# Steady-state reordering of the score matmuls on the tensor engine and of score masking and max negation on the vector engine

A Trainium2 kernel in raw Bass, reviewed for correctness before it was run.

## The reference

~~~python
import numpy as np
import jax
import jax.numpy as jnp
def _softmax(x, axis=-1):
    return jax.nn.softmax(x, axis=axis)
def _gelu(x):
    return jax.nn.gelu(x, approximate=True)
def _silu(x):
    return jax.nn.silu(x)
def _sigmoid(x):
    return jax.nn.sigmoid(x)
def _layernorm(x, axis=-1, eps=1e-05):
    m = jnp.mean(x, axis=axis, keepdims=True)
    v = jnp.var(x, axis=axis, keepdims=True)
    return (x - m) / jnp.sqrt(v + eps)
def _scatter_add(tgt, idx, src, axis=0):
    return tgt.at[idx].add(src)
def _segment_sum(src, seg, n):
    return jax.ops.segment_sum(src, seg, n)
kernel_name = 'mk_prb_d1_jaxref_r8_b9cc6a'
def setup_inputs(seed: int=0):
    np.random.seed(seed)
    _w = jnp.asarray
    def _L0_attn_setup():
        import jax, jax.numpy as jnp
        import numpy as np
        DIN = 128
        DOUT = 128
        key = jax.random.key(seed)
        kx, kq, kk, kv = jax.random.split(key, 4)
        B, T = (4, 256)
        x = jax.random.normal(kx, (B, T, DIN), dtype=jnp.float32)
        s = 1.0 / np.sqrt(DIN)
        Wq = jax.random.uniform(kq, (DOUT, DIN), minval=-s, maxval=s, dtype=jnp.float32)
        Wk = jax.random.uniform(kk, (DOUT, DIN), minval=-s, maxval=s, dtype=jnp.float32)
        Wv = jax.random.uniform(kv, (DOUT, DIN), minval=-s, maxval=s, dtype=jnp.float32)
        return {'x': x, 'Wq': Wq, 'Wk': Wk, 'Wv': Wv}
    _L0_attn_in = _L0_attn_setup()
    def _L0_ffn_setup():
        import jax, jax.numpy as jnp
        import numpy as np
        key = jax.random.key(seed)
        k1, k2, k3 = jax.random.split(key, 3)
        B, S, D, E, H = (4, 256, 128, 8, 128)
        x = jax.random.normal(k1, (B, S, D), dtype=jnp.float32)
        Wg = jax.random.normal(k2, (D, E), dtype=jnp.float32) / np.sqrt(D)
        We = jax.random.normal(k3, (E, D, H), dtype=jnp.float32) / np.sqrt(D)
        be = jnp.zeros((E, H), dtype=jnp.float32)
        return {'x': x, 'Wg': Wg, 'We': We, 'be': be}
    _L0_ffn_in = _L0_ffn_setup()
    _d = {'L0_attn_x': _L0_attn_in['x'], 'L0_attn_Wq': _L0_attn_in['Wq'], 'L0_attn_Wk': _L0_attn_in['Wk'], 'L0_attn_Wv': _L0_attn_in['Wv'], 'L0_ffn_Wg': _L0_ffn_in['Wg'], 'L0_ffn_We': _L0_ffn_in['We'], 'L0_ffn_be': _L0_ffn_in['be']}
    _x0 = _d['L0_attn_x']
    _d['L0_attn_x'] = jax.random.normal(jax.random.fold_in(jax.random.key(seed), 1), (8, 512, 128), dtype=_x0.dtype)
    del _x0
    return _d
def reference(L0_attn_x, L0_attn_Wq, L0_attn_Wk, L0_attn_Wv, L0_ffn_Wg, L0_ffn_We, L0_ffn_be):
    def _L0_attn_ref(x, Wq, Wk, Wv):
        import jax, jax.numpy as jnp
        import numpy as np
        DIN = 128
        DOUT = 128
        B, T, _ = x.shape
        q = jnp.einsum('btd,ed->bte', x, Wq)
        k = jnp.einsum('btd,ed->bte', x, Wk)
        v = jnp.einsum('btd,ed->bte', x, Wv)
        attn = jnp.einsum('bqe,bke->bqk', q, k)
        mask = jnp.tril(jnp.ones((T, T), dtype=attn.dtype))
        attn = attn * mask
        attn = jax.nn.softmax(attn / jnp.sqrt(jnp.asarray(T, attn.dtype)), axis=-1)
        return jnp.einsum('bqk,bke->bqe', attn, v)
    def _L0_ffn_ref(x, Wg, We, be):
        import jax, jax.numpy as jnp
        import numpy as np
        B, S, D = x.shape
        E = Wg.shape[1]
        T = B * S
        xf = x.reshape(T, D)
        gates = jax.nn.softmax(xf @ Wg, axis=-1)
        top_g, top_i = jax.lax.top_k(gates, 2)
        top_g = top_g / jnp.sum(top_g, axis=-1, keepdims=True)
        tok = jnp.arange(T)
        dispatch = jnp.zeros((E, T), dtype=gates.dtype)
        for i in range(2):
            dispatch = dispatch.at[top_i[:, i], tok].add(top_g[:, i])
        y = jnp.einsum('td,edh->eth', xf, We) + be[:, None, :]
        out = jnp.einsum('et,eth->th', dispatch, y)
        return out.reshape(B, S, -1)
    x = L0_attn_x
    xn = _layernorm(x, axis=-1)
    x = x + _L0_attn_ref(xn, L0_attn_Wq, L0_attn_Wk, L0_attn_Wv) + _L0_ffn_ref(xn, L0_ffn_Wg, L0_ffn_We, L0_ffn_be)
    return x
_drawn_inputs = setup_inputs
def setup_inputs(seed=0):
    import zlib
    import numpy as np
    out = dict(_drawn_inputs(seed))
    spreads = {'L0_ffn_be': (0.0, 0.1)}
    factors = {'L0_attn_Wq': 8.0, 'L0_attn_Wk': 8.0, 'L0_attn_Wv': 2.834}
    for name, (base, spread) in spreads.items():
        noise = np.random.default_rng([zlib.crc32(name.encode()), seed]).standard_normal(out[name].shape)
        drawn = base * np.exp(spread * noise) if base else spread * noise
        out[name] = jnp.asarray(drawn.astype(out[name].dtype))
    for name, factor in factors.items():
        out[name] = (out[name] * factor).astype(out[name].dtype)
    return out
~~~

## The kernel before

This version passed the check below.

Parts that the change does not touch are left out, as marked.

~~~python
from contextlib import ExitStack
import concourse.bass as bass
from concourse import mybir
F32 = mybir.dt.float32
F32R = mybir.dt.float32r
U32 = mybir.dt.uint32
ALU = mybir.AluOpType
ACT = mybir.ActivationFunctionType
AX_X = mybir.AxisListType.X
P = 128
EPS = 1e-5
RING = 4
SCORE_BANKS = 3
WARM = (5, 4, 14)
LOW = -3.0e38
COLS = {"C": 2 * P + 8, "A": 4 * P, "B": 3 * P}
OFF = {"C": 0, "A": COLS["C"], "B": COLS["C"] + COLS["A"]}
Y_AT, G_AT = P, 2 * P
FIRST_GROUPS = """C0@0 U@0 C1@0 C2@0 C3@0 SV@0 A0@0 B0@0 X@1 A1@0 B1@0 C0@1 U@1 C1@1 C2@1 A2@0""".split()
GROUPS = "C3 B2- B3- A3- SV DT- A0 B0 X+ A1 B1 C0+ U+ C1+ C2+ A2".split()
LAST_GROUPS = """B2@-2 C3@-1 B3@-2 A3@-2 SV@-1 DT@-2 A0@-1 B0@-1 A1@-1 B1@-1 A2@-1 B2@-1 B3@-1 A3@-1 DT@-1""".split()
ROWS = 32
G_ROW = 3
# ... lines 24 to 34 left out
def build(nc, x, w_attention, w_stacked, be, shapes, out):
    B, T, D = x.shape
    E = be.shape[0]
    NT = T // P
    assert D == P and NT == 4 and E == 8
    SCALE = float(T) ** -0.5
    NW = E * P + P + E
    x_v = x.rearrange("b (t p) d -> b p t d", p=P)
    out_v = out.rearrange("b (t p) d -> b p t d", p=P)
    with ExitStack() as ctx:
        def sb(name, shape, dt=F32):
            return ctx.enter_context(nc.sbuf_tensor(name, shape, dt))
        def ps(name):
            return ctx.enter_context(nc.psum_tensor(name, [P, 512], F32))
        def sem(name):
            return ctx.enter_context(nc.semaphore(name))
# ... lines 51 to 97 left out
        S = {n: sem(n) for n in names.split()}
# ... lines 99 to 119 left out
        @block.sync
        def _(sp):
            sp.dma_start(x_all[:, 0:NT * P].rearrange("p (t d) -> p t d", d=P), x_v[0]).then_inc(S["x0"], 16)
            sp.dma_start(w_f[:], w_stacked).then_inc(S["w_moe"], 16)
            sp.dma_start(x_all[:, NT * P:2 * NT * P].rearrange("p (t d) -> p t d", d=P), x_v[1]).then_inc(S["x1"], 16)
            for b in range(2, B):
                sp.dma_start(x_all[:, b * NT * P:(b + 1) * NT * P].rearrange("p (t d) -> p t d", d=P),
                             x_v[b]).then_inc(S["x_rest"], 16)
            def store(b):
                sp.wait_ge(S["fin_done"], b * NT + NT)
                sp.dma_start(out_v[b], o_s[:, b % 2, :, :]).then_inc(S[f"stored{b % 2}"], 16)
            for b in range(B - 1):
                store(b)
            b, t = B - 1, NT - 1
            sp.wait_ge(S["fin_done"], b * NT + t)
            sp.dma_start(out_v[b][:, 0:t, :], o_s[:, b % 2, 0:t, :]).then_inc(S[f"stored{b % 2}"], 16)
            sp.wait_ge(S["fin_done"], b * NT + NT)
            sp.dma_start(out_v[b][:, t, :], o_s[:, b % 2, t, :]).then_inc(S["stored_last"], 16)
            sp.wait_ge(S["stored_last"], 16)
            for i in range(2):
                sp.wait_ge(S[f"stored{i}"], 16 * (B // 2))
        @block.tensor
        def _(pe):
            def ring_free(g, b):
                n = place[g, b] - RING
                if n < 0:
                    return
                prev, b = sequence[n]
                if prev == "X":
                    pe.wait_ge(S["xl_ready"], b + 1)
                elif prev in ("U", "SV", "DT"):
                    pe.wait_ge(S[{"U": "ul_ready", "SV": "sv_rows_ready", "DT": "dt_ready"}[prev]], b + 1)
                else:
                    pe.wait_ge(S[{"C": "c_used", "A": "a_used", "B": "mix_ready"}[prev[0]]], NT * b + int(prev[1]) + 1)
            def three(dst, hi, lo, w_h, w_l, lo_ready=None):
                nc.tensor.matmul(dst, hi, w_h, start=True, stop=False)
                nc.tensor.matmul(dst, hi, w_l, start=False, stop=False)
                if lo_ready:
                    pe.wait_ge(*lo_ready)
                return nc.tensor.matmul(dst, lo, w_h, start=False, stop=True)
            def wide(b, k, t):
                ring_free(f"{k}{t}", b)
                if t == 0 and k == "C":
                    pe.wait_ge(S["xh_ready"], b + 1)
                    if b == 0:
                        pe.wait_ge(S["wcl_ready"], 1)
                if t == 0 and k in "AB" and b == 0:
                    pe.wait_ge(S["wla_ready" if k == "A" else "wlb_ready"], 1)
                c = slice(OFF[k], OFF[k] + COLS[k])
                r = slice(t * P, (t + 1) * P)
                three(bank(f"{k}{t}", b)[:, 0:COLS[k]], xT_hi[:, b % 2, r], xT_lo[:, b % 2, r], w_hi[:, c], w_lo[:, c],
                      (S["xl_ready"], b + 1) if t == 0 and k == "C" else None).then_inc(S["wide_done"], 1)
            def scores(b, t):
                if t == 0:
                    pe.wait_ge(S["uh_ready"], b + 1)
                if b * NT + t >= SCORE_BANKS:
                    pe.wait_ge(S["pt_ready"], b * NT + t + 1 - SCORE_BANKS)
                r, n = slice(t * P, (t + 1) * P), (t + 1) * P
                three(score_bank(b, t)[:, 0:n], uT_hi[:, b % 2, r], uT_lo[:, b % 2, r], xT_hi[:, b % 2, 0:n],
                      xT_lo[:, b % 2, 0:n], (S["ul_ready"], b + 1) if t == 0 else None).then_inc(S["scores_done"], 1)
            def transpose_probs(b, t):
                pe.wait_ge(S["exp_done"], b * NT + t + 1)
                for j in range(t + 1):
                    c = slice(j * P, (j + 1) * P)
                    last = nc.tensor.transpose(score_bank(b, t)[:, c], prob[:, t, c], ident[:])
                last.then_inc(S["pt_done"], 1)
            def attend(b, t):
                pe.wait_ge(S["pt_ready"], b * NT + t + 1)
                if t == 0:
                    pe.wait_ge(S["c_used"], b * NT + NT)
                    if b == 0:
                        pe.wait_ge(S["be_ready"], 1)
                    if b > 0:
                        pe.wait_ge(S["fin_done"], b * NT)
                for j in range(t + 1):
                    last = nc.tensor.matmul(attb[:, t * P:(t + 1) * P], probT[:, b % 2, t, j * P:(j + 1) * P],
                                            c_s[:, b % 2, j, 0:P], start=(t == 0), stop=False, skip_group_check=True)
                last.then_inc(S["pv_done"], 1)
            def transpose_x(b):
                ring_free("X", b)
                pe.wait_ge(S["xn_ready"], b + 1)
                for t in range(NT):
                    last = nc.tensor.transpose(bank("X", b)[:, t * P:(t + 1) * P], xn[:, t, :], ident[:])
                last.then_inc(S["xt_done"], 1)
            def project_u(b):
                ring_free("U", b)
                pe.wait_ge(S["xh_ready"], b + 1)
                dst = bank("U", b)[:, :]
                nc.tensor.matmul(dst, a_hi[:], xT_hi[:, b % 2, :], start=True, stop=False)
                nc.tensor.matmul(dst, a_lo[:], xT_hi[:, b % 2, :], start=False, stop=False)
                pe.wait_ge(S["xl_ready"], b + 1)
                nc.tensor.matmul(dst, a_hi[:], xT_lo[:, b % 2, :], start=False, stop=True).then_inc(S["u_done"], 1)
            def value_sums(b):
                ring_free("SV", b)
                pe.wait_ge(S["c_used"], b * NT + NT)
                for m in range(1, NT):
                    last = nc.tensor.matmul(bank("SV", b)[:, 0:P], suffix[:, m, :], c_s[:, b % 2, m, 0:P],
                                            start=(m == 1), stop=(m == NT - 1))
                last.then_inc(S["sv_done"], 1)
            def transpose_rows(b):
                ring_free("DT", b)
                pe.wait_ge(S["rows_ready"], b + 1)
                nc.tensor.transpose(bank("DT", b)[:, 0:P], lhs_rows[:].bitcast(F32), ident[:]).then_inc(S["dt_done"], 1)
            def bias(b):
                pe.wait_ge(S["sv_rows_ready"], b + 1)
                pe.wait_ge(S["dt_ready"], b + 1)
                nc.tensor.matmul(attb[:], lhsT_rows[:], rhs_rows[:].rearrange("p t h -> p (t h)"),
                                 start=False, stop=True, skip_group_check=True).then_inc(S["bias_done"], 1)
            def keep_warm(count):
                for _ in range(count):
                    nc.tensor.matmul(score[1][:, 0:P], ident[:], ident[:], start=True, stop=True)
            def expert_biases(b):
                pe.wait_ge(S["w_const"], 32)
                nc.tensor.matmul(attb[:, 0:P], shapes_s[0:E, 0:P], be_s[:], start=True, stop=True).then_inc(S["be_done"], 1)
            pe.wait_ge(S["ident_ready"], 1)
            keep_warm(WARM[0])
            pe.wait_ge(S["w_att"], 16)
            nc.tensor.matmul(score[0][:, 0:P], wqk_s[:, 0:P], wqk_s[:, P:2 * P], start=True, stop=True).then_inc(S["a_done"], 1)
            keep_warm(WARM[1])
            for t in (2, 3, 0, 1):
                done, count = [("xn_ready", 1), ("xn0_dve_ready", 3), ("xn0_dve_ready", 1), ("xn0_dve_ready", 2)][t]
                pe.wait_ge(S[done], count)
                last = nc.tensor.transpose((bank("X", 0) if t < 2 else late_x)[:, (t % 2) * P:(t % 2 + 1) * P], xn[:, t, :],
                                           ident[:])
                if t in (1, 3):
                    last.then_inc(S["xt_done" if t == 1 else "xt_late_done"], 1)
            pe.wait_ge(S["a_ready"], 1)
            expert_biases(0)
            wide(0, "C", 0)
            project_u(0)
            wide(0, "C", 1)
            wide(0, "C", 2)
            wide(0, "C", 3)
            scores(0, 0)
            value_sums(0)
            transpose_probs(0, 0)
            scores(0, 1)
            scores(0, 2)
            wide(0, "A", 0)
            wide(0, "B", 0)
            attend(0, 0)
            transpose_x(1)
            wide(0, "A", 1)
            scores(0, 3)
            wide(0, "B", 1)
            wide(1, "C", 0)
            project_u(1)
            transpose_probs(0, 1)
            wide(1, "C", 1)
            wide(1, "C", 2)
            wide(0, "A", 2)
            for n in range(1, B - 1):
                wide(n, "C", 3)
                wide(n - 1, "B", 2)
                wide(n - 1, "B", 3)
                attend(n - 1, 1)
                scores(n, 0)
                transpose_probs(n - 1, 2)
                wide(n - 1, "A", 3)
                transpose_probs(n - 1, 3)
                value_sums(n)
                attend(n - 1, 2)
                scores(n, 1)
                transpose_rows(n - 1)
                attend(n - 1, 3)
                bias(n - 1)
                wide(n, "A", 0)
                wide(n, "B", 0)
                scores(n, 2)
                transpose_x(n + 1)
                transpose_probs(n, 0)
                wide(n, "A", 1)
                wide(n, "B", 1)
                attend(n, 0)
                transpose_probs(n, 1)
                wide(n + 1, "C", 0)
                project_u(n + 1)
                scores(n, 3)
                wide(n + 1, "C", 1)
                wide(n + 1, "C", 2)
                wide(n, "A", 2)
            wide(B - 2, "B", 2)
            wide(B - 1, "C", 3)
            wide(B - 2, "B", 3)
            attend(B - 2, 1)
            transpose_probs(B - 2, 2)
            wide(B - 2, "A", 3)
            scores(B - 1, 0)
            transpose_probs(B - 2, 3)
            scores(B - 1, 1)
            value_sums(B - 1)
            attend(B - 2, 2)
            transpose_rows(B - 2)
            attend(B - 2, 3)
            bias(B - 2)
            wide(B - 1, "A", 0)
            transpose_probs(B - 1, 0)
            wide(B - 1, "B", 0)
            scores(B - 1, 2)
            wide(B - 1, "A", 1)
            wide(B - 1, "B", 1)
            scores(B - 1, 3)
            wide(B - 1, "A", 2)
            wide(B - 1, "B", 2)
            wide(B - 1, "B", 3)
            transpose_probs(B - 1, 1)
            wide(B - 1, "A", 3)
            attend(B - 1, 0)
            transpose_probs(B - 1, 2)
            transpose_probs(B - 1, 3)
            attend(B - 1, 1)
            attend(B - 1, 2)
            attend(B - 1, 3)
            transpose_rows(B - 1)
            bias(B - 1)
        @block.vector
        def _(dve):
            chain = Chain(dve, S["dve_chain"])
            def normal_stats(b, t):
                if t == 0 and b > 0:
                    dve.wait_ge(S["x1" if b == 1 else "x_rest"], 16 if b == 1 else 16 * (B - 2))
                nc.vector.bn_stats(stats[:, t, :], tile_ap(b, t)).then_inc(S["stats_ready"], 1)
            def normal_finish(b):
                dve.wait_ge(S["stats_ready"], b * NT + NT)
                for t in range(NT):
                    last = nc.vector.bn_aggr(mv[:, t, :], stats[:, t, :])
                chain.step(last)
                if b > 0:
                    dve.wait_ge(S["rstd_ready"], b)
                nc.vector.tensor_scalar_add(veps[:], mv[:, :, 1], EPS).then_inc(S["veps_ready"], 1)
                nc.vector.tensor_scalar(nmean[:], mv[:, :, 0], -1.0, None, ALU.mult).then_inc(S["nmean_ready"], 1)
            def split_lo(dst, src, hi, done):
                nc.vector.tensor_tensor(dst, src, hi.bitcast(F32), ALU.subtract).then_inc(done, 1)
            cnt = {}
            def gate_max(b):
                dve.wait_ge(S["c_used"], b * NT + NT)
                if b == 0:
                    dve.wait_ge(S["low_ready"], 1)
                for t in range(NT):
                    last = nc.vector.max(top8[:, t, 0:E], c_s[:, b % 2, t, G_AT:G_AT + E])
                cnt["top", b] = chain.mark(last)
            def gate_drop(b):
                chain.need(cnt["top", b])
                for t in range(NT):
                    last = nc.vector.match_replace(kept[:, t, :], top8[:, t, 2:2 + E], c_s[:, b % 2, t, G_AT:G_AT + E + 2], LOW)
                cnt["kept", b] = chain.mark(last)
            def gate_below(b):
                chain.need(cnt["kept", b])
                if b > 0:
                    dve.wait_ge(S["gexp_ready"], b)
                nc.vector.tensor_tensor(below[:], kept[:, :, 0:E], top8[:, :, 0:1].to_broadcast([P, NT, E]),
                                        ALU.subtract).then_inc(S["below_ready"], 1)
            def gate_sum(b):
                dve.wait_ge(S["gexp_ready"], b + 1)
                cnt["gsum", b] = chain.mark(nc.vector.tensor_reduce(gsum[:], gexp[:], AX_X, ALU.add))
            def gate_rec(b):
                chain.need(cnt["gsum", b])
                cnt["grec", b] = chain.mark(nc.vector.reciprocal(grec[:], gsum[:]))
            def gate_out(b):
                chain.need(cnt["grec", b])
                if b > 1:
                    dve.wait_ge(S["rows_ready"], b - 1)
                    dve.wait_ge(S["a_used"], (b - 1) * NT)
                    dve.wait_ge(S["mix_ready"], (b - 1) * NT)
                    dve.wait_ge(S["y7_ready"], b - 1)
                nc.vector.tensor_tensor(gate[:, b % 2, :, :], gexp[:], grec[:].unsqueeze(2).to_broadcast([P, NT, E]),
                                        ALU.mult).then_inc(S["gate_ready"], 1)
            def mix_b(b, t, i):
                if i == 0:
                    dve.wait_ge(S["wide_done"], wide_count("B", b, t))
                    if t == 0:
                        dve.wait_ge(S["gate_ready"], b + 1)
                    if b > 0:
                        dve.wait_ge(S["ffn_ready"], (b - 1) * NT + t + 1)
                else:
                    chain.need(cnt["mix", b, t, i - 1])
                before = tile_ap(b, t) if i == 0 else mix[:, t, i - 1, :]
                ins = nc.vector.scalar_tensor_tensor(mix[:, t, i, :], bank(f"B{t}", b)[:, i * P:(i + 1) * P],
                                                     gate[:, b % 2, t, 4 + i:5 + i], before, ALU.mult, ALU.add)
                if i < 2:
                    cnt["mix", b, t, i] = chain.mark(ins)
                else:
                    ins.then_inc(S["mix_ready"], 1)
            def mask_scores(b, t):
                dve.wait_ge(S["scores_done"], b * NT + t + 1)
                if t == 0 and b > 1:
                    dve.wait_ge(S["exp_done"], (b - 1) * NT)
                    dve.wait_ge(S["em_done"], b - 1)
                n = (t + 1) * P
                cnt["maxed", b, t] = chain.mark(nc.vector.tensor_tensor_reduce(
                    score_bank(b, t)[:, 0:n], score_bank(b, t)[:, 0:n], causal[:, (NT - 1 - t) * P:], SCALE,
                    0.0 if t < NT - 1 else -3e38, ALU.mult, ALU.max, accum_out=mx[:, b % 2, t:t + 1]))
            def negate_max(b, t):
                chain.need(cnt["maxed", b, t])
                nc.vector.tensor_scalar(nmx[:, b % 2, t:t + 1], mx[:, b % 2, t:t + 1], -1.0, None, ALU.mult
                                        ).then_inc(S["nmx_ready"], 1)
            def softmax_sum(b):
                dve.wait_ge(S["exp_done"], b * NT + NT)
                dve.wait_ge(S["em_done"], b + 1)
                if b > 1:
                    dve.wait_ge(S["rows_ready"], b - 1)
                cnt["tot0", b] = chain.mark(nc.vector.tensor_tensor(tot[:, b % 2, :], em[:, b % 2, :], masked_keys[:],
                                                                    ALU.mult))
            def softmax_tot(b):
                chain.need(cnt["tot0", b])
                nc.vector.tensor_tensor(tot[:, b % 2, :], tot[:, b % 2, :], rs[:, b % 2, :], ALU.add).then_inc(S["tot_ready"], 1)
            def softmax_rec(b):
                dve.wait_ge(S["tot_ready"], b + 1)
                nc.vector.reciprocal(rinv[:, b % 2, :], tot[:, b % 2, :]).then_inc(S["rinv_ready"], 1)
            def finish_tile(b, t):
                if t == 0:
                    dve.wait_ge(S["bias_done"], b + 1)
                    dve.wait_ge(S["rinv_ready"], b + 1)
                    if b > 1:
                        dve.wait_ge(S[f"stored{b % 2}"], b // 2 * 16)
                dve.wait_ge(S["ffn_ready"], b * NT + t + 1)
                nc.vector.scalar_tensor_tensor(o_s[:, b % 2, t, :], attb[:, t * P:(t + 1) * P], rinv[:, b % 2, t:t + 1],
                                               ffn[:, b % 2, t, :], ALU.mult, ALU.add).then_inc(S["fin_done"], 1)
            def sv_rows(b, t):
                if t == 0:
                    dve.wait_ge(S["svh_ready"], b + 1)
                    if b > 0:
                        dve.wait_ge(S["bias_done"], b)
                r = slice(t * ROWS, t * ROWS + G_ROW)
                ins = nc.vector.scalar_tensor_tensor(rhs_rows[r, t, :], sv_hi[r, :].bitcast(F32), shapes_s[r, P:P + 1],
                                                     bank("SV", b)[r, 0:P], ALU.mult, ALU.add)
                if t == NT - 2:
                    ins.then_inc(S["sv_rows_ready"], 1)
            def u_lo(b):
                dve.wait_ge(S["uh_ready"], b + 1)
                split_lo(uT_lo[:, b % 2, :], bank("U", b)[:], uT_hi[:, b % 2, :], S["ul_ready"])
            def x_lo(b):
                dve.wait_ge(S["xh_ready"], b + 1)
                split_lo(xT_lo[:, b % 2, :], bank("X", b)[:], xT_hi[:, b % 2, :], S["xl_ready"])
            def weights_lo(b):
                dve.wait_ge(S["wa_ready"], 1)
                split_lo(w_lo[:, a_cols], w_f[:, a_cols], w_hi[:, a_cols], S["wla_ready"])
            def bias_rhs(b):
                dve.wait_ge(S["beh_ready"], 1)
                dve.wait_ge(S["consts_ready"], 1)
                for t in range(NT):
                    r = slice(t * ROWS, (t + 1) * ROWS)
                    last = nc.vector.scalar_tensor_tensor(rhs_rows[r, t, :], sv_hi[r, :].bitcast(F32),
                                                          shapes_s[r, P:P + 1], attb[r, 0:P], ALU.mult, ALU.add)
                last.then_inc(S["be_ready"], 1)
            dve.wait_ge(S["x0"], 16)
            for t in range(NT):
                normal_stats(0, t)
            normal_finish(0)
            dve.wait_ge(S["wc_ready"], 1)
            split_lo(w_lo[:, c_cols], w_f[:, c_cols], w_hi[:, c_cols], S["wcl_ready"])
            dve.wait_ge(S["rstd0_ready"], 1)
            for t in (2, 3, 1):
                nc.vector.tensor_scalar(xn[:, t, :], tile_ap(0, t), mv[:, t, 0:1], rstd[:, t:t + 1], ALU.subtract,
                                        ALU.mult).then_inc(S["xn0_dve_ready"], 1)
            dve.wait_ge(S["ah_ready"], 1)
            split_lo(a_lo[:], score[0][:, 0:P], a_hi[:], S["a_ready"])
            early, late = slice(0, 2 * P), slice(2 * P, NT * P)
            dve.wait_ge(S["xh_late_ready"], 1)
            nc.vector.tensor_tensor(xT_lo[:, 0, late], late_x[:, early], xT_hi[:, 0, late].bitcast(F32), ALU.subtract)
            dve.wait_ge(S["xh_ready"], 1)
            split_lo(xT_lo[:, 0, early], bank("X", 0)[:, early], xT_hi[:, 0, early], S["xl_ready"])
            normal_stats(1, 0)
            normal_stats(1, 1)
            normal_stats(1, 2)
            normal_stats(1, 3)
            bias_rhs(0)
            u_lo(0)
            normal_finish(1)
            mask_scores(0, 0)
            negate_max(0, 0)
            gate_max(0)
            gate_drop(0)
            gate_below(0)
            weights_lo(0)
            gate_sum(0)
            sv_rows(0, 0)
            gate_rec(0)
            sv_rows(0, 1)
            gate_out(0)
            sv_rows(0, 2)
            mix_b(0, 0, 0)
            mask_scores(0, 1)
            negate_max(0, 1)
            mix_b(0, 0, 1)
            mix_b(0, 0, 2)
            x_lo(1)
            for n in range(1, B - 1):
                mask_scores(n - 1, 2)
                mix_b(n - 1, 1, 0)
                normal_stats(n + 1, 0)
                mix_b(n - 1, 1, 1)
                negate_max(n - 1, 2)
                mix_b(n - 1, 1, 2)
                normal_stats(n + 1, 1)
                normal_stats(n + 1, 2)
                u_lo(n)
                mask_scores(n - 1, 3)
                mix_b(n - 1, 2, 0)
                negate_max(n - 1, 3)
                mix_b(n - 1, 2, 1)
                normal_stats(n + 1, 3)
                gate_max(n)
                mix_b(n - 1, 3, 0)
                gate_drop(n)
                gate_below(n)
                softmax_sum(n - 1)
                mix_b(n - 1, 2, 2)
                softmax_tot(n - 1)
                normal_finish(n + 1)
                mix_b(n - 1, 3, 1)
                gate_sum(n)
                mix_b(n - 1, 3, 2)
                mask_scores(n, 0)
                softmax_rec(n - 1)
                negate_max(n, 0)
                gate_rec(n)
                mask_scores(n, 1)
                negate_max(n, 1)
                finish_tile(n - 1, 0)
                gate_out(n)
                sv_rows(n, 0)
                sv_rows(n, 1)
                sv_rows(n, 2)
                mix_b(n, 0, 0)
                finish_tile(n - 1, 1)
                mix_b(n, 0, 1)
                finish_tile(n - 1, 2)
                mix_b(n, 0, 2)
                finish_tile(n - 1, 3)
                x_lo(n + 1)
            mix_b(B - 2, 1, 0)
            mix_b(B - 2, 1, 1)
            mask_scores(B - 2, 2)
            mix_b(B - 2, 1, 2)
            negate_max(B - 2, 2)
            u_lo(B - 1)
            mask_scores(B - 2, 3)
            mix_b(B - 2, 2, 0)
            negate_max(B - 2, 3)
            gate_max(B - 1)
            gate_drop(B - 1)
            gate_below(B - 1)
            softmax_sum(B - 2)
            mix_b(B - 2, 2, 1)
            mix_b(B - 2, 2, 2)
            softmax_tot(B - 2)
            mask_scores(B - 1, 0)
            negate_max(B - 1, 0)
            mask_scores(B - 1, 1)
            softmax_rec(B - 2)
            mix_b(B - 2, 3, 0)
            mix_b(B - 2, 3, 1)
            gate_sum(B - 1)
            gate_rec(B - 1)
            mix_b(B - 2, 3, 2)
            negate_max(B - 1, 1)
            finish_tile(B - 2, 0)
            gate_out(B - 1)
            sv_rows(B - 1, 0)
            sv_rows(B - 1, 1)
            sv_rows(B - 1, 2)
            mix_b(B - 1, 0, 0)
            finish_tile(B - 2, 1)
            finish_tile(B - 2, 2)
            mix_b(B - 1, 0, 1)
            finish_tile(B - 2, 3)
            mix_b(B - 1, 1, 0)
            mix_b(B - 1, 0, 2)
            mask_scores(B - 1, 2)
            mix_b(B - 1, 2, 0)
            negate_max(B - 1, 2)
            mix_b(B - 1, 1, 1)
            mix_b(B - 1, 1, 2)
            mask_scores(B - 1, 3)
            negate_max(B - 1, 3)
            mix_b(B - 1, 3, 0)
            mix_b(B - 1, 2, 1)
            softmax_sum(B - 1)
            mix_b(B - 1, 2, 2)
            softmax_tot(B - 1)
            softmax_rec(B - 1)
            mix_b(B - 1, 3, 1)
            mix_b(B - 1, 3, 2)
            finish_tile(B - 1, 0)
            finish_tile(B - 1, 1)
            finish_tile(B - 1, 2)
            finish_tile(B - 1, 3)
        @block.scalar
        def _(act):
            act.dma_start(wqk_s[:], w_attention).then_inc(S["w_att"], 16)
            act.dma_start(be_s[:], be).then_inc(S["w_const"], 16)
            act.dma_start(shapes_s[:], shapes).then_inc(S["w_const"], 16)
            def normalize(b):
                act.wait_ge(S["rstd_ready"], b + 1)
                if b > 0:
                    act.wait_ge(S["xt_done"], b)
                for t in range(NT if b > 0 else 1):
                    last = nc.scalar.activation(xn[:, t, :], tile_ap(b, t), ACT.Identity, bias=nmr[:, t:t + 1],
                                                scale=rstd[:, t:t + 1])
                last.then_inc(S["xn_ready"], 1)
            def c_copy(b, t):
                act.wait_ge(S["wide_done"], wide_count("C", b, t))
                if t == 0 and b > 1:
                    act.wait_ge(S["pv_done"], (b - 1) * NT)
                    act.wait_ge(S["sv_done"], b - 1)
                    act.wait_ge(S["y7_ready"], b - 1)
                nc.scalar.copy(c_s[:, b % 2, t, 0:COLS["C"]], bank(f"C{t}", b)[:, 0:COLS["C"]]).then_inc(S["c_used"], 1)
            def gate_exp(b):
                act.wait_ge(S["below_ready"], b + 1)
                if b > 0:
                    act.wait_ge(S["gate_ready"], b)
                nc.scalar.activation(gexp[:], below[:], ACT.Exp).then_inc(S["gexp_ready"], 1)
            def scale_experts(b, t):
                if t == 0:
                    act.wait_ge(S["gate_ready"], b + 1)
                if b > 0:
                    act.wait_ge(S["ffn_ready"], (b - 1) * NT + t + 1)
                act.wait_ge(S["wide_done"], wide_count("A", b, t))
                for e in range(4):
                    last = nc.scalar.mul(ysc[:, t, e, :], bank(f"A{t}", b)[:, e * P:(e + 1) * P], gate[:, b % 2, t, e:e + 1])
                last.then_inc(S["a_used"], 1)
            def softmax_exp(b, t):
                act.wait_ge(S["nmx_ready"], b * NT + t + 1)
                if b > 0:
                    act.wait_ge(S["pt_done"], (b - 1) * NT + t + 1)
                if t == 0 and b > 1:
                    act.wait_ge(S["tot_ready"], b - 1)
                n = (t + 1) * P
                nc.scalar.activation(prob[:, t, 0:n], score_bank(b, t)[:, 0:n], ACT.Exp, bias=nmx[:, b % 2, t:t + 1],
                                     scale=1.0, accum_out=rs[:, b % 2, t:t + 1]).then_inc(S["exp_done"], 1)
            def masked_exp(b):
                act.wait_ge(S["nmx_ready"], b * NT + NT - 1)
                if b > 1:
                    act.wait_ge(S["rows_ready"], b - 1)
                nc.scalar.activation(em[:, b % 2, 0:NT - 1], nmx[:, b % 2, 0:NT - 1], ACT.Exp).then_inc(S["em_done"], 1)
            def probs_copy(b, t):
                act.wait_ge(S["pt_done"], b * NT + t + 1)
                if t == 0 and b > 1:
                    act.wait_ge(S["pv_done"], (b - 1) * NT)
                n = (t + 1) * P
                nc.scalar.copy(probT[:, b % 2, t, 0:n], score_bank(b, t)[:, 0:n]).then_inc(S["pt_ready"], 1)
            def u_hi(b):
                act.wait_ge(S["u_done"], b + 1)
                nc.scalar.copy(uT_hi[:, b % 2, :], bank("U", b)[:]).then_inc(S["uh_ready"], 1)
            def x_hi(b):
                act.wait_ge(S["xt_done"], b + 1)
                if b > 1:
                    act.wait_ge(S["wide_done"], max(wide_count(k, b - 2, NT - 1) for k in "ABC"))
                    act.wait_ge(S["scores_done"], (b - 1) * NT)
                nc.scalar.copy(xT_hi[:, b % 2, :], bank("X", b)[:]).then_inc(S["xh_ready"], 1)
            def biases_hi(b):
                act.wait_ge(S["be_done"], 1)
                nc.scalar.copy(sv_hi[:], attb[:, 0:P]).then_inc(S["beh_ready"], 1)
            def sv_high(b):
                act.wait_ge(S["sv_done"], b + 1)
                if b == 0:
                    act.wait_ge(S["be_ready"], 1)
                if b > 0:
                    act.wait_ge(S["sv_rows_ready"], b)
                nc.scalar.copy(sv_hi[:], bank("SV", b)[:, 0:P]).then_inc(S["svh_ready"], 1)
            def rows_copy(b):
                act.wait_ge(S["dt_done"], b + 1)
                if b > 0:
                    act.wait_ge(S["bias_done"], b)
                nc.scalar.copy(lhsT_rows[:], bank("DT", b)[:, 0:P]).then_inc(S["dt_ready"], 1)
            act.wait_ge(S["ones_ready"], 1)
            nc.scalar.activation(warm[:], ones[:, 0, 0, 0:1], ACT.Exp)
            act.wait_ge(S["w_moe"], 16)
            nc.scalar.copy(w_hi[:, c_cols], w_f[:, c_cols]).then_inc(S["wc_ready"], 1)
            act.wait_ge(S["a_done"], 1)
            nc.scalar.copy(a_hi[:], score[0][:, 0:P]).then_inc(S["ah_ready"], 1)
            nc.scalar.copy(w_hi[:, b_cols], w_f[:, b_cols]).then_inc(S["wb_ready"], 1)
            normalize(0)
            early, late = slice(0, 2 * P), slice(2 * P, NT * P)
            act.wait_ge(S["xt_late_done"], 1)
            nc.scalar.copy(xT_hi[:, 0, late], late_x[:, early]).then_inc(S["xh_late_ready"], 1)
            act.wait_ge(S["xt_done"], 1)
            nc.scalar.copy(xT_hi[:, 0, early], bank("X", 0)[:, early]).then_inc(S["xh_ready"], 1)
            nc.scalar.copy(w_hi[:, a_cols], w_f[:, a_cols]).then_inc(S["wa_ready"], 1)
# ... lines 700 to 873 left out
_INS = ['L0_attn_x', 'L0_attn_Wq', 'L0_attn_Wk', 'L0_attn_Wv', 'L0_ffn_Wg', 'L0_ffn_We', 'L0_ffn_be']
_OUT = ((8, 512, 128), 'float32')
def kernel(**inputs):
# ... lines 877 to 892 left out
    for k, a in arrays.items():
        args.append(nc.dram_tensor(k, a.shape, _mybir.dt.from_np(a.dtype), kind="ExternalInput").ap())
    shape, dtype = _OUT
    o = nc.dram_tensor("out_0_dram", shape, _mybir.dt.from_np(_np.dtype(dtype)), kind="ExternalOutput").ap()
# ... lines 897 to 899 left out
~~~

## The change

The change retunes the software pipeline for the middle batches. On the tensor engine, `scores(n, 0)` is issued before `attend(n - 1, 1)`, and `scores(n, 1)` moves behind `bias(n - 1)`, so the previous batch's attention rows close sooner and `finish_tile` can start earlier. On the vector engine, masking and max negation for tile 1 are placed after `sv_rows(n, 2)`, to match the later arrival of those scores. Semaphores, banks and arithmetic are meant to stay as they were.

~~~diff
--- before.py
+++ after.py
@@ -271,19 +271,19 @@
             for n in range(1, B - 1):
                 wide(n, "C", 3)
                 wide(n - 1, "B", 2)
                 wide(n - 1, "B", 3)
+                scores(n, 0)
                 attend(n - 1, 1)
-                scores(n, 0)
                 transpose_probs(n - 1, 2)
                 wide(n - 1, "A", 3)
                 transpose_probs(n - 1, 3)
                 value_sums(n)
                 attend(n - 1, 2)
-                scores(n, 1)
                 transpose_rows(n - 1)
                 attend(n - 1, 3)
                 bias(n - 1)
+                scores(n, 1)
                 wide(n, "A", 0)
                 wide(n, "B", 0)
                 scores(n, 2)
                 transpose_x(n + 1)
@@ -540,8 +540,10 @@
                 gate_out(n)
                 sv_rows(n, 0)
                 sv_rows(n, 1)
                 sv_rows(n, 2)
+                mask_scores(n, 1)
+                negate_max(n, 1)
                 mix_b(n, 0, 0)
                 finish_tile(n - 1, 1)
                 mix_b(n, 0, 1)
                 finish_tile(n - 1, 2)
~~~

## The check

The check is the build for the chip, then a run in the instruction-level simulator with its race detector on. The run must end, and the outputs must be finite and agree with the reference within bounds. The ways it can end:

A. it passes
B. a data race: two accesses to the same memory (SBUF, PSUM or DRAM) that nothing orders, a PSUM bank conflict among them
C. a semaphore race: a wait that different increments can meet, or an increment or clear that is not ordered with a wait and can change what the wait sees
D. deadlock or hang: instructions wait on each other for ever, whether the build finds the cycle, the simulator stops, or the run times out
E. NaN or inf turns up in an output or on the way
F. wrong values: finite, but they differ from the reference by more than the check allows
G. a read of memory that was never written or still holds another tile's data, or an access out of bounds
H. the build refuses the kernel: no space, an operand or instruction that the hardware rules do not allow, or a check of the builder such as low-precision accumulation
I. the chip stops the program with an error

## The review, before the run

**Tensor-engine moves.** `scores(n, 0)` waits for `pt_ready` >= 4n-2, exactly what `attend(n - 1, 1)` waits for. It also needs `uh_ready` and `ul_ready`, and `u_lo(n)` on the vector engine does not depend on that attend. Score order stays (n,0), (n,1), (n,2), (n,3), so `scores_done` counts and bank rotation hold. Ring groups keep their order, so `ring_free` and `wide_count` are unaffected.

**Deadlock.** The vector engine still waits for `scores(n, 1)` at the old early place, before `finish_tile(n - 1, 0)`. The tensor engine reaches those scores only after `bias(n - 1)`, which needs `sv_rows_ready` >= n (previous trip) and `dt_ready` >= n.
- `softmax_tot(n-1)` and `mix_b(n-1,2,2)` (for the DT slot) precede the early mask in vector order.
- A cycle would need the scalar engine to run `softmax_exp(n, 1)` before `rows_copy(n - 1)`. That order is in omitted lines. The old schedule placed `finish_tile(n - 1, 0)` directly after `negate_max(n, 1)`, which suggests `rows_copy` comes first.

**Least trusted: `mask_scores(n, 1)` and `negate_max(n, 1)` in the vector loop.** The diff adds this pair after `sv_rows(n, 2)` and removes nothing. The original pair after `gate_rec(n)` remains: the last hunk starts at line 540 on both sides, so no net lines were deleted above it, and no hunk touches the pair. Each trip now runs the pair twice.

*Count of `nmx_ready`.* Two increments come before the loop. In trip n=1, (0,2) and (0,3) make 4, (1,0) makes 5, the first (1,1) makes 6 and the repeat makes 7. `softmax_exp` waits for `b * NT + t + 1`.
- `softmax_exp(1,1)` is released at 6, by the first pair, with nothing to hold it for the repeat.
- `softmax_exp(1,2)` waits for 7, which the repeat supplies before `mask_scores(1,2)` and `negate_max(1,2)` run in the next trip.
- `masked_exp(1)` also waits for 7.
- The surplus grows by one per trip, to six.

*Memory.* `mask_scores` works in place on `score_bank(b, t)`. For (1,1) that is a rotating bank that `softmax_exp(1,1)` reads after count 6, together with `nmx[:, 1, 1:2]`. The repeat writes the same bank and the repeated `negate_max` writes the same `nmx` column.
- The repeat's own wait, `scores_done` >= 6, is already satisfied and says nothing about `exp_done`. The extra waits in `mask_scores` apply only at `t == 0`.
- Vector waits between the two calls at n=1, besides those on `dve_chain`, are `bias_done`, `rinv_ready`, `ffn_ready` and `svh_ready`. `bias(0)` precedes `scores(1,1)`, so it cannot imply the exponential finished.
- Only `svh_ready` could order it, if `sv_high(1)` followed `softmax_exp(1,1)` in the omitted scalar order. Even then `softmax_exp(1,2)` at count 7 is unordered with the later writes of its bank and `nmx` column.
- `transpose_probs(n,1)` is ordered after the repeat, because `attend(n,0)` waits for `fin_done` of the previous batch. The unprotected party is the scalar read.

The skill page "PSUM — Partial Sum Buffer" says the hardware does not arbitrate when ScalarE and VectorE use one bank and quadrant together.

**Values.** The repeat would also scale already scaled scores and rewrite `nmx` with the wrong maximum. `masked_exp` would then disagree with the probabilities. That error would surface after the unordered access.

**Safe.**
- `chain.need` takes the latest mark in program order, so both negations follow their own mask.
- `nmx_ready` has one incrementing engine, so there is no semaphore ambiguity.
- Excess increments cannot make a >= wait hang.
- Shapes and dtypes are unchanged, so a build refusal is unlikely.

Chances: A 2%, B 71%, C 3%, D 11%, E 2%, F 6%, G 4%, H 1%, I 0%.

Forecast: B.

## The result

The version failed with a data race.

~~~text
RaceCondition: Single-core race (core 0)
WRITE(mx) without proper synchronization with prior op READ(mx) which is DVE instruction #104, but this WRITE is only synchronized with DVE instructions through #103.
Prior Instruction I-1230 : DVE TensorScalarPtr wait:S[dve_chain]>=26 out=[dt.float32@nmx_set+5:[[8, 128], [1, 1]]] in=[dt.float32@mx_set+5:[[8, 128], [1, 1]], -1] op0=AluOpType.mult reverse0=False op1=AluOpType.bypass reverse1=False apply_transpose=False is_tensor_scalar_addr=False is_scalar_tensor_tensor=False is_tensor_tensor_scan=False negate_second_output=False  update:S[nmx_ready]++1
Current Instruction I-1243 : DVE TENSOR_TENSOR_REDUCE_MULT_MAX wait:S[scores_done]>=6 out=[dt.float32@score2_set:[[512, 128], [1, 256]], dt.float32@mx_set+5:[[8, 128], [1, 1]]] in=[dt.float32@score2_set:[[512, 128], [1, 256]], dt.float32@causal_set+256:[[512, 128], [1, 256]], 0, 0.04419417382415922] isa_opcode=174 verify=True op_name=TENSOR_TENSOR_REDUCE_MULT_MAX rd1_en=True subdim=0 shape=CustomDveShape.TTSS imm2=0.0 row=1 perf_max=0 stateful=False 
~~~

## The repair

A later version passed the same check. Against the failing version:

~~~diff
--- before.py
+++ after.py
@@ -396,18 +396,20 @@
                 before = tile_ap(b, t) if i == 0 else mix[:, t, i - 1, :]
                 ins = nc.vector.scalar_tensor_tensor(mix[:, t, i, :], bank(f"B{t}", b)[:, i * P:(i + 1) * P],
                                                      gate[:, b % 2, t, 4 + i:5 + i], before, ALU.mult, ALU.add)
                 if i < 2:
                     cnt["mix", b, t, i] = chain.mark(ins)
                 else:
                     ins.then_inc(S["mix_ready"], 1)
             def mask_scores(b, t):
                 dve.wait_ge(S["scores_done"], b * NT + t + 1)
+                if b > 1:
+                    dve.wait_ge(S["nmx_ready"], (b - 2) * NT + t + 1)
                 if t == 0 and b > 1:
                     dve.wait_ge(S["exp_done"], (b - 1) * NT)
                     dve.wait_ge(S["em_done"], b - 1)
                 n = (t + 1) * P
                 cnt["maxed", b, t] = chain.mark(nc.vector.tensor_tensor_reduce(
                     score_bank(b, t)[:, 0:n], score_bank(b, t)[:, 0:n], causal[:, (NT - 1 - t) * P:], SCALE,
                     0.0 if t < NT - 1 else -3e38, ALU.mult, ALU.max, accum_out=mx[:, b % 2, t:t + 1]))
             def negate_max(b, t):
                 chain.need(cnt["maxed", b, t])
@@ -528,20 +530,18 @@
                 softmax_tot(n - 1)
                 normal_finish(n + 1)
                 mix_b(n - 1, 3, 1)
                 gate_sum(n)
                 mix_b(n - 1, 3, 2)
                 mask_scores(n, 0)
                 softmax_rec(n - 1)
                 negate_max(n, 0)
                 gate_rec(n)
-                mask_scores(n, 1)
-                negate_max(n, 1)
                 finish_tile(n - 1, 0)
                 gate_out(n)
                 sv_rows(n, 0)
                 sv_rows(n, 1)
                 sv_rows(n, 2)
                 mask_scores(n, 1)
                 negate_max(n, 1)
                 mix_b(n, 0, 0)
                 finish_tile(n - 1, 1)
~~~

## Which parts matter

Each of these was run through the same check:

- only the part of the repair at lines 405 to 405 (from `if t == 0 and b > 1:`) of the failing version: failed with a data race, as before
- only the part of the repair at lines 537 to 538 (from `mask_scores(n, 1)`) of the failing version: passed the check

## Why

**The lines.** The change added `mask_scores(n, 1)` and `negate_max(n, 1)` after `sv_rows(n, 2)`. It left the same pair after `gate_rec(n)`, so each trip of the middle vector loop runs both calls twice on the same tile.

**Reading the message.** The current instruction waits `S[scores_done]>=6`. `mask_scores` waits for `b * NT + t + 1`, and 4b + t + 1 = 6 gives b = 1, t = 1, so this is trip n = 1. `mx_set+5` agrees: `mx[:, b % 2, t:t + 1]` is 1 * 4 + 1 = 5. The prior instruction reads `mx` at the same offset and updates `nmx_ready`, so it is a `negate_max(1, 1)`. It is the first of the two, because in code order the repeated `mask_scores(1, 1)` stands between them.

**Order of events on the vector engine in trip 1.**
1. The first `mask_scores(1, 1)` writes `mx` through `accum_out`.
2. The first `negate_max(1, 1)` waits on the chain (`dve_chain` >= 26), reads `mx` and increments only `nmx_ready`.
3. `finish_tile(0, 0)`, `gate_out(1)` and three `sv_rows` follow.
4. The repeated `mask_scores(1, 1)` writes `mx` again.

The wait in step 2 covers the mask just before it, which fits "through #103", with the negation as #104. This numbering is inferred, since `Chain` is in lines left out.

Nothing in steps 3 and 4 proves that the negation has finished reading. Nothing in the vector block waits on `nmx_ready`. `gate_out` needs only the reciprocal's mark, which is older than the mask. The `exp_done` wait in `mask_scores` applies only at `t == 0 and b > 1`, and its count `(b - 1) * NT` reaches only the exponentials up to batch b - 2. The detector therefore reports a write after a read on one engine that nothing proves finished.

**Further damage, not run.**
- The repeat scales scores in `score_bank(1, 1)` that are already scaled, and it recomputes the maximum.
- It adds a surplus `nmx_ready`: 2 before the loop, then 4, 5, 6, and 7 from the repeat. `softmax_exp(1, 1)` may start at 6, beside the repeat. `softmax_exp(1, 2)` may start at 7, before tile 2 is masked.

The tool stopped at the first race, so none of this was observed.

**The repair.** Deleting the early pair alone passed. It is a cure: there is one in-place scaling, one write of `mx` and one `nmx_ready` increment per tile again. The remaining pair stands where the tensor engine's later `scores(n, 1)` suits it.

The added wait `(b - 2) * NT + t + 1` on `nmx_ready` alone failed with a data race, as before. It is skipped at b = 1. For larger b it refers to the use of that `mx` column two batches earlier, not to the negation in the same trip. The existing `exp_done` wait at t = 0 already implies that older ordering, because each `softmax_exp` waits on `nmx_ready`. The wait has nothing to do with this fault.

**Not settled.** The tensor-engine moves are kept in the passing version, so they are not at fault. Whether keeping the early pair and deleting the late one would pass was not run.

## On a chip

The reported pair alone would probably do no harm: the Trainium skill's tensor-engine page calls the VectorE queue strict FIFO, and several Vector instructions stand between the read of `mx` and its rewrite. The duplicated pair itself would do harm by the code, since it scales a tile's scores twice and releases later exponentials at least one count early; if ScalarE reads the bank while VectorE rewrites it, the PSUM page of the Trainium skill says the hardware does not arbitrate, so data can be wrong and a collision error raised. None of this was run on a chip.

## The review in hindsight

The forecast letter and the place were right. The deciding step was reading the hunk header: "The original pair after `gate_rec(n)` remains: the last hunk starts at line 540 on both sides". From there the review counted the surplus `nmx_ready` correctly.

The collision it named is not the one the tool reported first. It said "The unprotected party is the scalar read", meaning the score bank and the `nmx` column. It never listed `mx`, which `mask_scores` also writes through `accum_out=mx[:, b % 2, t:t + 1]`.

Under "Safe" it noted that "both negations follow their own mask". That checks the read after the write, but not the next write after the read. The code shows the gap: `negate_max` signals only `nmx_ready`, and no line of the vector block waits on it. The review did not examine whether same-engine program order would be accepted there.

The review left open whether `svh_ready` might order the exponential of tile (1,1) ahead of the repeat. The detector's "only synchronized with DVE instructions through #103" speaks against such a path. The deadlock doubt did not come true in trip 1, where the run reached the repeat.

## What to carry to other kernels

When a schedule edit moves a call, check that the diff removes the old call as well as adding the new one; hunk line offsets show the net number of lines added or deleted above. For a call run twice, list every operand it writes, accumulator outputs included, and ask what proves the previous reader has finished. That applies to a reader on the same engine too: here the race detector did not accept the vector engine's program order between a read and a later write. Recount the semaphore increments, since a duplicate can release later waits early without any hang.
